# Widening the projection matmul for dt, B and C in the scan stage to a full 128-column stationary operand, with a one-time zero fill of the padding

A Trainium2 kernel in raw Bass, reviewed for correctness before it was run.

## The reference

~~~python
import numpy as np
import jax
import jax.numpy as jnp
def _softmax(x, axis=-1):
    return jax.nn.softmax(x, axis=axis)
def _gelu(x):
    return jax.nn.gelu(x, approximate=True)
def _silu(x):
    return jax.nn.silu(x)
def _sigmoid(x):
    return jax.nn.sigmoid(x)
def _layernorm(x, axis=-1, eps=1e-05):
    m = jnp.mean(x, axis=axis, keepdims=True)
    v = jnp.var(x, axis=axis, keepdims=True)
    return (x - m) / jnp.sqrt(v + eps)
def _scatter_add(tgt, idx, src, axis=0):
    return tgt.at[idx].add(src)
def _segment_sum(src, seg, n):
    return jax.ops.segment_sum(src, seg, n)
kernel_name = 'mk_sandwich_d2_jaxref_r8_1c7667'
def setup_inputs(seed: int=0):
    np.random.seed(seed)
    _w = jnp.asarray
    def _L0_attn_setup():
        import jax, jax.numpy as jnp
        import numpy as np
        B, S, D = (2, 256, 512)
        H = 32
        HD = D // H
        THETA = 10000.0
        def _rope_cos_sin(seq_len, head_dim, theta=THETA):
            inv = 1.0 / theta ** (np.arange(0, head_dim, 2)[:head_dim // 2].astype(np.float32) / head_dim)
            t = np.arange(seq_len)
            f = np.outer(t, inv).astype(np.float32)
            return (jnp.asarray(np.cos(f)), jnp.asarray(np.sin(f)))
        def _apply_rotary(x, cos, sin):
            xr = x.astype(jnp.float32).reshape(*x.shape[:-1], HD // 2, 2)
            x0, x1 = (xr[..., 0], xr[..., 1])
            c = cos[None, :, None, :]
            s = sin[None, :, None, :]
            o0 = x0 * c - x1 * s
            o1 = x0 * s + x1 * c
            return jnp.stack((o0, o1), axis=-1).reshape(*x.shape[:-1], HD)
        key = jax.random.key(seed)
        ks = jax.random.split(key, 5)
        std = 0.02
        return {'x': jax.random.normal(ks[0], (B, S, D), dtype=jnp.float32), 'wq': jax.random.normal(ks[1], (D, D), dtype=jnp.float32) * std, 'wk': jax.random.normal(ks[2], (D, D), dtype=jnp.float32) * std, 'wv': jax.random.normal(ks[3], (D, D), dtype=jnp.float32) * std, 'wo': jax.random.normal(ks[4], (D, D), dtype=jnp.float32) * std}
    _L0_attn_in = _L0_attn_setup()
    def _L0_ffn_setup():
        import jax, jax.numpy as jnp
        import numpy as np
        IN_F = 512
        OUT_F = 512
        N_CLUSTERS = 64
        THRESHOLD = 0.01
        TEMPERATURE = 0.1
        BATCH, SEQ = (4, 256)
        key = jax.random.key(seed)
        k1, k2, k3, k4, k5 = jax.random.split(key, 5)
        s = 1.0 / np.sqrt(IN_F)
        return {'input': jax.random.normal(k1, (BATCH, SEQ, IN_F), dtype=jnp.float32), 'weight': jax.random.normal(k2, (OUT_F, IN_F), dtype=jnp.float32) * s, 'bias': jax.random.uniform(k3, (OUT_F,), dtype=jnp.float32, minval=-s, maxval=s), 'centroids': jax.random.normal(k4, (N_CLUSTERS, IN_F), dtype=jnp.float32) * s, 'assignments': jax.random.randint(k5, (OUT_F,), 0, N_CLUSTERS, dtype=jnp.int32)}
    _L0_ffn_in = _L0_ffn_setup()
    def _L1_attn_setup():
        import jax, jax.numpy as jnp
        import numpy as np
        from jax import lax
        H = 512
        DIN = 1024
        N = 16
        K = 4
        R = 32
        B_SZ = 2
        L = 256
        EPS = 1e-06
        def rmsnorm(x, w):
            return x * lax.rsqrt(jnp.mean(x * x, axis=-1, keepdims=True) + EPS) * w
        def _selective_scan(x, dt, A, Bm, Cm):
            xT = jnp.transpose(x, (2, 0, 1))
            dtT = jnp.transpose(dt, (2, 0, 1))
            BT = jnp.transpose(Bm, (2, 0, 1))
            CT = jnp.transpose(Cm, (2, 0, 1))
            def step(h, inp):
                x_t, dt_t, B_t, C_t = inp
                dA = jnp.exp(dt_t[..., None] * A)
                dBx = dt_t[..., None] * B_t[:, None, :] * x_t[..., None]
                h = dA * h + dBx
                y = jnp.einsum('bdn,bn->bd', h, C_t)
                return (h, y)
            h0 = jnp.zeros((x.shape[0], x.shape[1], A.shape[1]), dtype=x.dtype)
            _, ys = lax.scan(step, h0, (xT, dtT, BT, CT))
            return jnp.transpose(ys, (1, 2, 0))
        key = jax.random.key(seed)
        ks = jax.random.split(key, 8)
        hidden_states = jax.random.normal(ks[0], (B_SZ, L, H), dtype=jnp.float32)
        s = 0.02
        in_proj_w = jax.random.normal(ks[1], (H, 2 * DIN), dtype=jnp.float32) * s
        conv_w = jax.random.normal(ks[2], (DIN, K), dtype=jnp.float32) * 0.2
        conv_b = jax.random.normal(ks[3], (DIN,), dtype=jnp.float32) * 0.02
        x_proj_w = jax.random.normal(ks[4], (R + 2 * N, DIN), dtype=jnp.float32) * s
        dt_proj_w = jax.random.normal(ks[5], (DIN, R), dtype=jnp.float32) * s
        dt_bias = jax.random.normal(ks[6], (DIN,), dtype=jnp.float32) * 0.5 - 4.0
        A_log = jnp.log(jnp.broadcast_to(jnp.arange(1, N + 1, dtype=jnp.float32)[None, :], (DIN, N)))
        D_param = jnp.ones((DIN,), dtype=jnp.float32)
        out_proj_w = jax.random.normal(ks[7], (H, DIN), dtype=jnp.float32) * s
        dt_ln_w = jnp.ones((R,), dtype=jnp.float32)
        B_ln_w = jnp.ones((N,), dtype=jnp.float32)
        C_ln_w = jnp.ones((N,), dtype=jnp.float32)
        return dict(hidden_states=hidden_states, in_proj_w=in_proj_w, conv_w=conv_w, conv_b=conv_b, x_proj_w=x_proj_w, dt_proj_w=dt_proj_w, dt_bias=dt_bias, A_log=A_log, D_param=D_param, out_proj_w=out_proj_w, dt_ln_w=dt_ln_w, B_ln_w=B_ln_w, C_ln_w=C_ln_w)
    _L1_attn_in = _L1_attn_setup()
    def _L1_ffn_setup():
        import jax, jax.numpy as jnp
        import numpy as np
        B, S, D_IN, D_OUT = (2, 256, 512, 512)
        E, K, R = (8, 2, 16)
        SCALING = 32.0 / 16.0
        key = jax.random.key(seed)
        ks = jax.random.split(key, 6)
        x = jax.random.normal(ks[0], (B, S, D_IN), dtype=jnp.float32)
        gate_w = jax.random.normal(ks[1], (E, D_IN), dtype=jnp.float32) * 0.02
        base_w = jax.random.normal(ks[2], (D_OUT, D_IN), dtype=jnp.float32) * 0.02
        base_b = jax.random.normal(ks[3], (D_OUT,), dtype=jnp.float32) * 0.02
        lora_A = jax.random.normal(ks[4], (E, R, D_IN), dtype=jnp.float32) * 0.02
        lora_B = jax.random.normal(ks[5], (E, D_OUT, R), dtype=jnp.float32) * 0.02
        return {'x': x, 'gate_w': gate_w, 'base_w': base_w, 'base_b': base_b, 'lora_A': lora_A, 'lora_B': lora_B}
    _L1_ffn_in = _L1_ffn_setup()
    _d = {'L0_attn_x': _L0_attn_in['x'], 'L0_attn_wq': _L0_attn_in['wq'], 'L0_attn_wk': _L0_attn_in['wk'], 'L0_attn_wv': _L0_attn_in['wv'], 'L0_attn_wo': _L0_attn_in['wo'], 'L0_ffn_weight': _L0_ffn_in['weight'], 'L0_ffn_bias': _L0_ffn_in['bias'], 'L0_ffn_centroids': _L0_ffn_in['centroids'], 'L0_ffn_assignments': _L0_ffn_in['assignments'], 'L1_attn_in_proj_w': _L1_attn_in['in_proj_w'], 'L1_attn_conv_w': _L1_attn_in['conv_w'], 'L1_attn_conv_b': _L1_attn_in['conv_b'], 'L1_attn_x_proj_w': _L1_attn_in['x_proj_w'], 'L1_attn_dt_proj_w': _L1_attn_in['dt_proj_w'], 'L1_attn_dt_bias': _L1_attn_in['dt_bias'], 'L1_attn_A_log': _L1_attn_in['A_log'], 'L1_attn_D_param': _L1_attn_in['D_param'], 'L1_attn_out_proj_w': _L1_attn_in['out_proj_w'], 'L1_attn_dt_ln_w': _L1_attn_in['dt_ln_w'], 'L1_attn_B_ln_w': _L1_attn_in['B_ln_w'], 'L1_attn_C_ln_w': _L1_attn_in['C_ln_w'], 'L1_ffn_gate_w': _L1_ffn_in['gate_w'], 'L1_ffn_base_w': _L1_ffn_in['base_w'], 'L1_ffn_base_b': _L1_ffn_in['base_b'], 'L1_ffn_lora_A': _L1_ffn_in['lora_A'], 'L1_ffn_lora_B': _L1_ffn_in['lora_B']}
    _x0 = _d['L0_attn_x']
    _d['L0_attn_x'] = jax.random.normal(jax.random.fold_in(jax.random.key(seed), 1), (2, 1024, 512), dtype=_x0.dtype)
    del _x0
    return _d
def reference(L0_attn_x, L0_attn_wq, L0_attn_wk, L0_attn_wv, L0_attn_wo, L0_ffn_weight, L0_ffn_bias, L0_ffn_centroids, L0_ffn_assignments, L1_attn_in_proj_w, L1_attn_conv_w, L1_attn_conv_b, L1_attn_x_proj_w, L1_attn_dt_proj_w, L1_attn_dt_bias, L1_attn_A_log, L1_attn_D_param, L1_attn_out_proj_w, L1_attn_dt_ln_w, L1_attn_B_ln_w, L1_attn_C_ln_w, L1_ffn_gate_w, L1_ffn_base_w, L1_ffn_base_b, L1_ffn_lora_A, L1_ffn_lora_B):
    def _L0_attn_ref(x, wq, wk, wv, wo):
        import jax, jax.numpy as jnp
        import numpy as np
        B, S, D = (2, 256, 512)
        H = 32
        HD = D // H
        THETA = 10000.0
        def _rope_cos_sin(seq_len, head_dim, theta=THETA):
            inv = 1.0 / theta ** (np.arange(0, head_dim, 2)[:head_dim // 2].astype(np.float32) / head_dim)
            t = np.arange(seq_len)
            f = np.outer(t, inv).astype(np.float32)
            return (jnp.asarray(np.cos(f)), jnp.asarray(np.sin(f)))
        def _apply_rotary(x, cos, sin):
            xr = x.astype(jnp.float32).reshape(*x.shape[:-1], HD // 2, 2)
            x0, x1 = (xr[..., 0], xr[..., 1])
            c = cos[None, :, None, :]
            s = sin[None, :, None, :]
            o0 = x0 * c - x1 * s
            o1 = x0 * s + x1 * c
            return jnp.stack((o0, o1), axis=-1).reshape(*x.shape[:-1], HD)
        b, s, d = x.shape
        q = (x @ wq).reshape(b, s, H, HD)
        k = (x @ wk).reshape(b, s, H, HD)
        v = (x @ wv).reshape(b, s, H, HD)
        cos, sin = _rope_cos_sin(s, HD)
        q = _apply_rotary(q, cos, sin)
        k = _apply_rotary(k, cos, sin)
        scale = 1.0 / jnp.sqrt(jnp.float32(HD))
        scores = jnp.einsum('bqhd,bkhd->bhqk', q, k) * scale
        causal = jnp.tril(jnp.ones((s, s), dtype=bool))
        scores = jnp.where(causal[None, None], scores, jnp.finfo(scores.dtype).min)
        probs = jax.nn.softmax(scores, axis=-1)
        out = jnp.einsum('bhqk,bkhd->bqhd', probs, v).reshape(b, s, d)
        return out @ wo
    def _L0_ffn_ref(input, weight, bias, centroids, assignments):
        import jax, jax.numpy as jnp
        import numpy as np
        IN_F = 512
        OUT_F = 512
        N_CLUSTERS = 64
        THRESHOLD = 0.01
        TEMPERATURE = 0.1
        BATCH, SEQ = (4, 256)
        shape = input.shape
        x = input.reshape(-1, shape[-1])
        dots = jax.nn.softmax(x @ centroids.T / TEMPERATURE, axis=-1)
        hits = dots > THRESHOLD
        query_sel = jnp.any(hits, axis=1)
        cluster_sel = jnp.any(hits, axis=0)
        row_sel = cluster_sel[assignments]
        dense = x @ weight.T + bias
        out = jnp.where(query_sel[:, None] & row_sel[None, :], dense, jnp.zeros((), dense.dtype))
        return out.reshape(*shape[:-1], -1)
    def _L1_attn_ref(hidden_states, in_proj_w, conv_w, conv_b, x_proj_w, dt_proj_w, dt_bias, A_log, D_param, out_proj_w, dt_ln_w, B_ln_w, C_ln_w):
        import jax, jax.numpy as jnp
        import numpy as np
        from jax import lax
        H = 512
        DIN = 1024
        N = 16
        K = 4
        R = 32
        B_SZ = 2
        L = 256
        EPS = 1e-06
        def rmsnorm(x, w):
            return x * lax.rsqrt(jnp.mean(x * x, axis=-1, keepdims=True) + EPS) * w
        def _selective_scan(x, dt, A, Bm, Cm):
            xT = jnp.transpose(x, (2, 0, 1))
            dtT = jnp.transpose(dt, (2, 0, 1))
            BT = jnp.transpose(Bm, (2, 0, 1))
            CT = jnp.transpose(Cm, (2, 0, 1))
            def step(h, inp):
                x_t, dt_t, B_t, C_t = inp
                dA = jnp.exp(dt_t[..., None] * A)
                dBx = dt_t[..., None] * B_t[:, None, :] * x_t[..., None]
                h = dA * h + dBx
                y = jnp.einsum('bdn,bn->bd', h, C_t)
                return (h, y)
            h0 = jnp.zeros((x.shape[0], x.shape[1], A.shape[1]), dtype=x.dtype)
            _, ys = lax.scan(step, h0, (xT, dtT, BT, CT))
            return jnp.transpose(ys, (1, 2, 0))
        proj = hidden_states @ in_proj_w
        x, z = jnp.split(proj, 2, axis=-1)
        x = jnp.transpose(x, (0, 2, 1))
        z = jnp.transpose(z, (0, 2, 1))
        Lq = x.shape[-1]
        xp = jnp.pad(x, ((0, 0), (0, 0), (K - 1, 0)))
        xc = conv_b[None, :, None]
        for k in range(K):
            xc = xc + conv_w[None, :, k:k + 1] * xp[:, :, k:k + Lq]
        xc = jax.nn.silu(xc)
        ssm_p = jnp.einsum('bdl,ed->ble', xc, x_proj_w)
        dt_r = rmsnorm(ssm_p[..., :R], dt_ln_w)
        Bm = rmsnorm(ssm_p[..., R:R + N], B_ln_w)
        Cm = rmsnorm(ssm_p[..., R + N:], C_ln_w)
        dt = jnp.einsum('blr,dr->bdl', dt_r, dt_proj_w)
        dt = jax.nn.softplus(dt + dt_bias[None, :, None])
        A = -jnp.exp(A_log)
        Bm = jnp.transpose(Bm, (0, 2, 1))
        Cm = jnp.transpose(Cm, (0, 2, 1))
        ys = _selective_scan(xc, dt, A, Bm, Cm)
        y = (ys + D_param[None, :, None] * xc) * jax.nn.silu(z)
        return jnp.einsum('bdl,hd->blh', y, out_proj_w)
    def _L1_ffn_ref(x, gate_w, base_w, base_b, lora_A, lora_B):
        import jax, jax.numpy as jnp
        import numpy as np
        B, S, D_IN, D_OUT = (2, 256, 512, 512)
        E, K, R = (8, 2, 16)
        SCALING = 32.0 / 16.0
        gate_logits = jnp.einsum('bsd,ed->bse', x, gate_w)
        weights, selected = jax.lax.top_k(gate_logits, K)
        weights = jax.nn.softmax(weights.astype(jnp.float32), axis=2).astype(x.dtype)
        result = jnp.einsum('bsd,od->bso', x, base_w) + base_b
        w_full = jnp.sum(jax.nn.one_hot(selected, E, dtype=x.dtype) * weights[..., None], axis=2)
        low = jnp.einsum('bsd,erd->ebsr', x, lora_A)
        lora_out = jnp.einsum('ebsr,eor,bse->bso', low, lora_B, w_full)
        result = result + SCALING * lora_out
        return result
    x = L0_attn_x
    x = x + _layernorm(_L0_attn_ref(_layernorm(x, axis=-1), L0_attn_wq, L0_attn_wk, L0_attn_wv, L0_attn_wo), axis=-1)
    x = x + _layernorm(_L0_ffn_ref(_layernorm(x, axis=-1), L0_ffn_weight, L0_ffn_bias, L0_ffn_centroids, L0_ffn_assignments), axis=-1)
    x = x + _layernorm(_L1_attn_ref(_layernorm(x, axis=-1), L1_attn_in_proj_w, L1_attn_conv_w, L1_attn_conv_b, L1_attn_x_proj_w, L1_attn_dt_proj_w, L1_attn_dt_bias, L1_attn_A_log, L1_attn_D_param, L1_attn_out_proj_w, L1_attn_dt_ln_w, L1_attn_B_ln_w, L1_attn_C_ln_w), axis=-1)
    x = x + _layernorm(_L1_ffn_ref(_layernorm(x, axis=-1), L1_ffn_gate_w, L1_ffn_base_w, L1_ffn_base_b, L1_ffn_lora_A, L1_ffn_lora_B), axis=-1)
    return x
_drawn_inputs = setup_inputs
def setup_inputs(seed=0):
    import zlib
    import numpy as np
    out = dict(_drawn_inputs(seed))
    spreads = {'L1_attn_D_param': (1.0, 0.2),
     'L1_attn_dt_ln_w': (1.0, 0.6),
     'L1_attn_B_ln_w': (1.0, 0.2),
     'L1_attn_C_ln_w': (1.0, 0.547)}
    factors = {'L0_ffn_bias': 2.945, 'L1_attn_dt_proj_w': 4.483, 'L1_ffn_base_b': 2.984}
    for name, (base, spread) in spreads.items():
        noise = np.random.default_rng([zlib.crc32(name.encode()), seed]).standard_normal(out[name].shape)
        drawn = base * np.exp(spread * noise) if base else spread * noise
        out[name] = jnp.asarray(drawn.astype(out[name].dtype))
    for name, factor in factors.items():
        out[name] = (out[name] * factor).astype(out[name].dtype)
    return out
~~~

## The kernel before

This version passed the check below.

Parts that the change does not touch are left out, as marked.

~~~python
from collections import namedtuple
from contextlib import ExitStack
import concourse.bass as bass
from concourse import mybir
ALU = mybir.AluOpType
ACT = mybir.ActivationFunctionType
AX = mybir.AxisListType
F32 = mybir.dt.float32
BF16 = mybir.dt.bfloat16
I32 = mybir.dt.int32
ds = bass.ds
P = 128
D = 512
KC = D // P
B = 2
S = 1024
ST = S // P
BLK = 512
NB = B * S // BLK
TB = BLK // P
H = 32
HD = D // H
HH = H // 2
HC = HH * HD
QH = 4
NQ = HH // QH
GH = P // HD
NSPLIT = 6
OUTS = QH + 1
QK = NSPLIT * HD
Q_PARTS = (0, 0, 0, 1, 1, 2)
K_PARTS = (0, 1, 2, 0, 1, 0)
VW = 32
LN_EPS = 1e-5
def semaphores(nc, ctx, stage, names):
    return namedtuple(stage, names)(*(ctx.enter_context(nc.semaphore(f"{stage}_{name}")) for name in names.split()))
# ... lines 37 to 42 left out
SCORE_UNITS = [(j, h, k) for j, k in enumerate((1, 1, 1, 1, 2, 2, 4, 4)) for h in range(0, QH, k)]
VALUE_UNITS = [(j, half) for j in range(ST) for half in range(j // TB, 2)]
MAX_UNITS = [(i, p, h, k) for i, ks in enumerate(((4,), (2,), (1,), (1,), (1, 4), (1, 2), (1, 1), (1, 1)))
             for p, k in enumerate(ks) for h in range(0, QH, k)]
ORDER = "SMMSMSMMSMSMMSMWMMSSMWMMSSMMWMSMSMWMMSWMMSSMMWMSMSMWMSMMWSTSWMSMMWMSMWMWM"
EARLY = ORDER[ORDER.index("T"):].count("M")
NW = len(VALUE_UNITS)
NMAX = len(MAX_UNITS) + 1
NPROJ = 2 * 2 * 2 + ST
RD = NPROJ
RDQ = len(SCORE_UNITS) + 2
COPY_AFTER = (VALUE_UNITS.index((TB - 1, 0)), NW - 1)
# ... lines 55 to 64 left out
READS = reads_behind()
LAST_SCORE = [max(u for u, (j, h, k) in enumerate(SCORE_UNITS) if j == t) for t in range(ST)]
BESIDE = 12
# ... lines 68 to 77 left out
def attention_stage(nc, ctx, ps, ident_f, x, w_qkv, rope, ident, masks, att_o, att_l):
    with ExitStack() as mem:
        def sb(name, shape, dt=F32):
            return mem.enter_context(nc.sbuf_tensor(name, shape, dt))
# ... lines 82 to 113 left out
        scratch = nc.dram_tensor("split_parts", (2, 3, GH, HD, S), BF16, kind="Internal").ap()
# ... lines 115 to 142 left out
        with nc.Fori(0, B) as b:
            with nc.Block() as block:
# ... lines 145 to 167 left out
                def _(act):
# ... lines 169 to 174 left out
                    for t in range(ST):
                        act.wait_ge(n.tr, t + 1)
                        act.activation(xnT[:, :, t * P:t * P + P],
                                       ps[:, t % 4, :].rearrange("p (c n) -> p c n", c=KC), ACT.Copy).then_inc(n.ev, 1)
                @block.tensor
                def _(pe):
# ... lines 181 to 187 left out
            with nc.Fori(0, 2) as hf:
                units = [(w, g, tb) for g in range(2) for w in (1, 0) for tb in range(2)]
                NU = len(units)
                rep, kept = (a.rep0, a.rep1), (a.kept0, a.kept1)
                with nc.Block() as block:
# ... lines 193 to 335 left out
                    def _(act):
                        def take(u):
                            act.wait_ge(a.proj, u + 1)
                            if u < NU:
                                if u >= 2:
                                    act.wait_ge(a.swap, u - 1)
                                act.activation(q_raw[:, u % 2, :], ps[:, 2 + u % 4, :], ACT.Copy,
                                               scale=HD ** -0.5 if units[u][0] == 0 else 1.0).then_inc(a.act_rd, 1)
                            else:
                                act.activation(vh[:, u - NU, :, 0:HD],
                                               ps[:, 2 + u % 4, 0:HC].rearrange("p (h d) -> p h d", d=HD),
                                               ACT.Copy).then_inc(a.act_rd, 1)
                        take(0)
                        for u in range(NU):
                            take(u + 1)
                            act.wait_ge(a.rot, u + 1)
                            if u >= 2:
                                act.wait_ge(kept[u % 2], 16 * (u // 2))
                            act.activation(parts[:, u % 2, 0, :], q_rot[:, u % 2, :], ACT.Copy).then_inc(a.hi, 1)
                            act.wait_ge(a.rest, u + 1)
                            act.activation(parts[:, u % 2, 1, :], q_rest[:, u % 2, :], ACT.Copy).then_inc(a.mid, 1)
                        for u in range(NU + 1, NPROJ):
                            take(u)
                        def exps(q, u):
                            first = isinstance(q, int) and q == 0
                            j, h, heads = SCORE_UNITS[u]
                            w = S - j * P
                            if j >= 2:
                                act.wait_ge(a.pv, q * NW + VALUE_UNITS.index((j - 2, 1)) + 1)
                            elif not first:
                                act.wait_ge(a.pv, q * NW + j - 1)
                            act.wait_ge(a.scores, q * len(SCORE_UNITS) + u + 1)
# ... lines 368 to 376 left out
                        def quad(q):
                            first = isinstance(q, int) and q == 0
                            s, w = 0, 0
                            for what in ORDER:
# ... lines 381 to 383 left out
                                elif what == "W":
                                    if w in COPY_AFTER:
                                        half = COPY_AFTER.index(w)
                                        act.wait_ge(a.pv, q * NW + w + 1)
                                        if half == 0 and not first:
                                            act.wait_ge(a.out, q * (16 * OUTS))
                                        act.activation(o_sb[:, BLK * half:BLK * half + BLK], o_ps[:, BLK * half:BLK * half + BLK],
                                                       ACT.Copy).then_inc(a.act_rd, 1)
                                    w += 1
                        quad(0)
# ... lines 394 to 477 left out
NC = 64
HIT = 0.01
TEMPERATURE = 0.1
def dense_stage(nc, ctx, ps, keep, x1, dn, x, att_o, att_l, wo, w_dense, w_cent, bias,
# ... lines 482 to 485 left out
    T = B * ST
    with ExitStack() as mem:
        def sb(name, shape, dt=F32):
            return mem.enter_context(nc.sbuf_tensor(name, shape, dt))
# ... lines 490 to 507 left out
        with nc.Block() as block:
# ... lines 509 to 578 left out
            def _(act):
# ... lines 580 to 588 left out
                for i in range(T + 4):
# ... lines 590 to 603 left out
                    if 0 <= t < T:
# ... lines 605 to 607 left out
                        act.activation(xnT[:, t % 4, :, :].rearrange("p c n -> p (c n)"), ps[:, 2 + t % 2, :],
                                       ACT.Copy).then_inc(s.ev, 1)
            @block.gpsimd
            def _(pool):
# ... lines 612 to 682 left out
DI = 1024
MT = DI // P
NS = 16
RK = 32
CONV = 4
NX = RK + 2 * NS
RMS_EPS = 1e-6
ROWS_AT_ONCE = 4
NBC = 2 * NS // ROWS_AT_ONCE
X2_LAG = 5
RING = 4
SPB = S // BLK
def tile(t, m):
    return t[:, m, :] if isinstance(m, int) else t[:, ds(m, 1), :].rearrange("p a n -> p (a n)")
def col(t, m, n=None):
    if n is not None:
        return tile(t, m)[:, n:n + 1]
    return t[:, m:m + 1] if isinstance(m, int) else t[:, ds(m, 1)]
def scan_weights(nc, ctx, t):
    def sb(name, shape, dt=F32):
        return ctx.enter_context(nc.sbuf_tensor(name, shape, dt))
    w = namedtuple("weights", "cw cb xw nw mean dtw na dp")(
        sb("cw", [P, MT, CONV]), sb("cb", [P, MT]), sb("xw", [P, MT, NX]), sb("nw", [NX, 1]), sb("mean", [NX, NX]),
        sb("dtw", [RK + 1, DI]), sb("na", [P, MT, NS]), sb("dp", [P, MT]))
    return w, ((w.cw[:], t["L1_attn_conv_w"].rearrange("(m p) k -> p m k", p=P)),
               (w.cb[:], t["conv_b"]),
               (w.xw[:], t["w_x"].rearrange("(m p) n -> p m n", p=P)),
               (w.nw[:], t["norm_w"]),
               (w.mean[:], t["mean"]),
               (w.dtw[:], t["w_dt"]),
               (w.na[:], t["L1_attn_A_log"].rearrange("(m p) n -> p m n", p=P)),
               (w.dp[:], t["d_skip"]))
def scan_stage(nc, ctx, ps, keep, work, xnT, weights_in, w_in, bc, x2_out, y_out):
    r = semaphores(nc, ctx, "r", "a neg dt_ones")
    i1 = semaphores(nc, ctx, "n", "masked st1 ag1 ln1 rs1 up x2 st2 ag2 ln2 rs2 xn tr ev store")
    s = semaphores(nc, ctx, "m", "wx0 wx1 wz0 wz1 px padded head tap conv xc pz zs xw_sel xp sq mean lnx rsx "
                   "dt_in bc_sb bc_out dtm dt_sel skip_sel ab ex lg dts u skip da dbx h carry hc ys gate y0 y1")
    bc_load = [ctx.enter_context(nc.semaphore(f"m_bc{i}")) for i in range(NBC)]
    wx, wz, y_store = (s.wx0, s.wx1), (s.wz0, s.wz1), (s.y0, s.y1)
    PY, PX, PZ, PDT, PXP, PMEAN = 0, (2, 7), 3, 4, 5, 6
    with ExitStack() as mem:
        def sb(name, shape, dt=F32):
            return mem.enter_context(nc.sbuf_tensor(name, shape, dt))
        cw, cb, xw, nw, mean, dtw, na, dp = weights_in
        skip = sb("skip", [P, 2, P])
        dtm_w = sb("dtm_w", [RK + 1, 2, P])
        conv_carry = sb("conv_carry", [P, MT, CONV - 1])
        state = sb("state", [P, MT, NS])
        x2 = work[:, 0:B * ST, :]
        dn = work[:, B * ST:2 * B * ST, :]
        bcb = work
        xc = sb("xc", [P, MT, BLK])
        sz = sb("sz", [P, MT, BLK])
        dts = sb("dts", [P, 2, BLK])
        u = sb("u", [P, 2, BLK])
        soft = keep.rows
        wxr = sb("wxr", [P, 2, KC, P])
        wzr = sb("wzr", [P, 2, KC, P])
        pad = sb("pad", [P, 2, BLK + CONV - 1])
        acc = sb("acc", [P, 2, BLK])
        xw_one = sb("xw_one", [P, 2, NX])
        dtT = sb("dtT", [RK + 1, BLK])
        bcT = sb("bcT", [NX, BLK])
        da = sb("da", [P, RING, BLK])
        dbx = sb("dbx", [P, RING, BLK])
        hs = sb("hs", [P, RING, BLK])
        hc = sb("hc", [P, RING, BLK])
        yo = sb("yo", [P, 2, BLK])
        T2 = B * ST
        st1, mv1, ln1, rs1 = sb("n_st1", [P, T2, 6]), sb("n_mv1", [P, T2, 2]), sb("n_ln1", [P, T2]), sb("n_rs1", [P, T2])
        st2, mv2, ln2, rs2 = sb("n_st2", [P, T2, 6]), sb("n_mv2", [P, T2, 2]), sb("n_ln2", [P, T2]), sb("n_rs2", [P, T2])
        up, xn = da[:, 0:2, :], dbx[:, 0:2, :]
        def turns(eng, k, turn):
            apart = 3 if k == 0 else 1
            for m in range(apart):
                turn(k, m, m % 2)
            with eng.Fori(0, (MT - 1 - apart) // 2) as i:
                for step in range(2):
                    turn(k, i * 2 + (apart + step), (apart + step) % 2)
            turn(k, MT - 1, 1)
        def start(x2_tile, turn):
            m = 0
            for i in range(T2 + X2_LAG):
                x2_tile(i)
                if i >= TB + X2_LAG - 1 and (i - TB - X2_LAG + 1) % 2 == 0:
                    turn(-1, m, m % 2)
                    m += 1
            for m in range(m, MT):
                turn(-1, m, m % 2)
        def kind(k, m):
            first, last = isinstance(m, int) and m == 0, isinstance(m, int) and m == MT - 1
            return k >= 0, k < NB - 1, (k >= 0 if first else k < NB - 1), first, last
        with nc.Block() as block:
            @block.sync
            def _(sp):
                def load(k, m, par):
                    T = k * MT + m
                    _, px, pz, first, _ = kind(k, m)
                    if px:
                        if from_on(T + MT, 2):
                            sp.wait_ge(s.px, T + MT - 1)
                        sp.dma_start(wxr[:, par, :, :], weight_tile(m)).then_inc(wx[par], 16)
                    if pz:
                        if from_on(T + MT - 1, 2):
                            sp.wait_ge(s.pz, T + MT - 2)
                        sp.dma_start(wzr[:, 1 - par, :, :], weight_tile(2 * MT - 1 if first else m + (MT - 1))).then_inc(wz[1 - par], 16)
                def weight_tile(i):
                    return w_in[i] if isinstance(i, int) else w_in[ds(i, 1), :, :, :].rearrange("a p c n -> (a p) c n")
                def turn(k, m, par):
                    scans, px, _, first, last = kind(k, m)
                    if last and px:
                        load(k + 1, 0, 0)
# ... lines 795 to 800 left out
                def store(k, m, par):
                    first = isinstance(m, int) and m == 0
                    sp.wait_ge(s.gate, k * MT + m)
                    kb, mb = (k - 1, MT - 1) if first else (k, m - 1)
                    dst = y_out[kb, :, mb, :] if isinstance(mb, int) else y_out[kb, :, ds(mb, 1), :].rearrange("p a n -> p (a n)")
                    sp.dma_start(dst, yo[:, 1 - par, :]).then_inc(y_store[1 - par], 16)
                def broadcast(j):
# ... lines 808 to 810 left out
                    if j:
                        for q in bc_load:
                            sp.wait_ge(q, 16 * j)
                    sp.dma_start(bc[:, :], bcT[RK:NX, :]).then_inc(s.bc_out, 16)
                    sp.wait_ge(s.bc_out, 16 * (j + 1))
                    for i in range(NBC):
# ... lines 817 to 837 left out
            def _(pe):
                def project_x(k, m, par, c):
                    T = k * MT + m
# ... lines 841 to 846 left out
                            pe.wait_ge(s.padded, T + MT - 1)
                    mm = pe.matmul(ps[:, PX[par], :], wxr[:, par, c, :], xnT[:, c, (k + 1) * BLK:(k + 2) * BLK],
                                   start=(c == 0), stop=(c == KC - 1))
                    if c == KC - 1:
                        mm.then_inc(s.px, 1)
                def project_z(k, m, par, c):
                    T = k * MT + m
                    first = kind(k, m)[3]
                    j = k if first else k + 1
                    if c == 0:
                        pe.wait_ge(wz[1 - par], weights_z(k, m, par))
                        if from_on(T + MT - 1, 1):
                            pe.wait_ge(s.zs, T + MT - 1)
                    mm = pe.matmul(ps[:, PZ, :], wzr[:, 1 - par, c, :], xnT[:, c, j * BLK:(j + 1) * BLK],
                                   start=(c == 0), stop=(c == KC - 1))
                    if c == KC - 1:
                        mm.then_inc(s.pz, 1)
                def step_sizes(q, par, first):
                    if from_on(q, 1):
                        pe.wait_ge(s.dts, q)
                    if first:
                        pe.wait_ge(s.dt_in, q // MT + 1)
                    pe.wait_ge(s.dt_sel, q + 1)
                    pe.matmul(ps[:, PDT, :], dtm_w[:, par, :], dtT[:], start=True, stop=True).then_inc(s.dtm, 1)
                def turn(k, m, par):
                    T = k * MT + m
                    scans, px, pz, first, last = kind(k, m)
                    if scans:
                        if from_on(T, 2):
                            pe.wait_ge(s.gate, T - 1)
                        pe.wait_ge(s.skip_sel, T + 1)
                        pe.matmul(ps[:, PY + par, :], skip[:, par, :], tile(xc, m), start=True, stop=False).then_inc(s.skip, 1)
                    for n in range(NS):
                        for c in ((n,) if not last else (2 * n, 2 * n + 1)):
                            if px and c < KC:
                                project_x(k, m, par, c)
                        c = n - (NS - KC if last else KC + 1)
                        if pz and 0 <= c < KC:
                            project_z(k, m, par, c)
                        if scans and not last and n == KC:
                            step_sizes(T + 1, 1 - par, False)
                        if px and n == (9 if last else NS - 1):
                            pe.wait_ge(s.xc, T + MT + 1)
                            pe.wait_ge(s.xw_sel, T + MT + 1)
                            if first and scans:
                                pe.wait_ge(s.dt_in, k + 1)
                                pe.wait_ge(s.bc_sb, k + 1)
                            pe.matmul(ps[0:NX, PXP, :], xw_one[:, par, :], tile(xc, m), start=first, stop=last).then_inc(s.xp, 1)
                        if last and px and n == 10:
                            pe.wait_ge(s.sq, k + 2)
                            pe.matmul(ps[0:NX, PMEAN, :], mean[:], soft[0:NX, :], start=True, stop=True).then_inc(s.mean, 1)
                        if last and px and n == 12:
                            step_sizes(T + 1, 0, True)
                        if scans:
                            pe.wait_ge(s.hc, T * NS + n + 1)
                            pe.matmul(ps[:, PY + par, :], keep.ident[:], hc[:, n % RING, :],
                                      start=False, stop=(n == NS - 1)).then_inc(s.ys, 1)
                def x2_tile(i):
                    t = i - X2_LAG
                    if 0 <= t < T2:
                        pe.wait_ge(i1.xn, t + 1)
                        if t >= 2:
                            pe.wait_ge(i1.ev, t - 1)
                        for k in range(KC):
                            mm = pe.transpose(ps[:, PY + t % 2, k * P:k * P + P], xn[:, t % 2, k * P:k * P + P], keep.ident[:])
                        mm.then_inc(i1.tr, 1)
                start(x2_tile, turn)
                pe.wait_ge(i1.ev, T2)
                for k in range(NB):
                    turns(pe, k, turn)
            @block.scalar
            def _(act):
                def take_x(k, m, par):
                    U = (k + 1) * MT + m
                    act.wait_ge(s.px, U + 1)
                    if from_on(U, 2):
                        act.wait_ge(s.conv, CONV * (U - 1))
                        act.wait_ge(s.xc, U - 1)
                    act.activation(pad[:, par, CONV - 1:], ps[:, PX[par], :], ACT.Copy).then_inc(s.padded, 1)
                    act.activation(acc[:, par, :], ps[:, PX[par], :], ACT.Identity, bias=col(cb, m),
                                   scale=col(cw, m, CONV - 1)).then_inc(s.tap, 1)
                def silu_z(T, m):
                    act.wait_ge(s.pz, T + MT)
                    if from_on(T, 1):
                        act.wait_ge(s.gate, T)
                    act.activation(tile(sz, m), ps[:, PZ, :], ACT.Silu).then_inc(s.zs, 1)
                def silus(k, m, par):
                    T = k * MT + m
                    scans, px, pz, first, last = kind(k, m)
                    if px:
                        act.wait_ge(s.conv, CONV * (T + MT + 1))
                        if scans:
                            act.wait_ge(s.skip, T + 1)
                            act.wait_ge(s.u, T + 1)
                        act.activation(tile(xc, m), acc[:, par, :], ACT.Silu).then_inc(s.xc, 1)
                    if pz and not last:
                        silu_z(T, MT - 1 if first else m - 1)
                    if px or pz:
                        act.preload_act_table_set("natural_log_exp_and_others")
                def select(q, m, par):
                    if from_on(q, 2):
                        act.wait_ge(s.dtm, q - 1)
                        act.wait_ge(s.skip, q - 1)
                    act.activation(dtm_w[:, par, :], dtw[:, m * P:m * P + P] if isinstance(m, int)
                                   else dtw[:, ds(m * P, P)], ACT.Copy).then_inc(s.dt_sel, 1)
                    act.activation(skip[:, par, :], keep.ident[:], ACT.Copy, scale=col(dp, m)).then_inc(s.skip_sel, 1)
                def softplus(q):
                    act.wait_ge(s.dtm, q + 1)
                    if from_on(q, 1):
                        act.wait_ge(s.dts, q)
                    act.activation(soft[:], ps[:, PDT, :], ACT.Abs).then_inc(s.ab, 1)
                    act.wait_ge(s.ab, q + 1)
                    act.activation(soft[:], soft[:], ACT.Exp, scale=-1.0).then_inc(s.ex, 1)
                    act.wait_ge(s.ex, q + 1)
                    act.activation(soft[:], soft[:], ACT.Ln, bias=1.0).then_inc(s.lg, 1)
                def keep_state(T, m, n):
                    act.wait_ge(s.h, T * NS + n + 1)
                    act.activation(col(state, m, n), hs[:, n % RING, BLK - 1:BLK], ACT.Copy).then_inc(s.carry, 1)
                def turn(k, m, par):
                    T = k * MT + m
                    scans, px, pz, first, last = kind(k, m)
                    for n in range(NS):
                        if first and scans and n == 4:
                            silu_z(T - 1, MT - 2)
                            act.preload_act_table_set("natural_log_exp_and_others")
                        if px and n == (8 if last else 9):
                            take_x(k, m, par)
                        if n == 5 and (scans and not last or last and px):
                            select(T + 1, 0 if last else m + 1, 1 - par)
                        if n == (10 if last else 14):
                            silus(k, m, par)
                        if scans and not last and n == 10:
                            softplus(T + 1)
                        if px and n == 5:
                            if from_on(T + MT, 2):
                                act.wait_ge(s.xp, T + MT - 1)
                            act.activation(xw_one[:, par, :], tile(xw, m), ACT.Copy).then_inc(s.xw_sel, 1)
                        if last and px and n == 11:
                            act.wait_ge(s.xp, (k + 2) * MT)
                            act.activation(soft[0:NX, :], ps[0:NX, PXP, :], ACT.Square).then_inc(s.sq, 1)
                        if last and px and n == 13:
                            act.wait_ge(s.mean, k + 2)
                            act.activation(soft[0:NX, :], ps[0:NX, PMEAN, :], ACT.Ln, bias=RMS_EPS).then_inc(s.lnx, 1)
                            act.wait_ge(s.lnx, k + 2)
                            act.activation(soft[0:NX, :], soft[0:NX, :], ACT.Exp, scale=-0.5).then_inc(s.rsx, 1)
                        if last and px and n == 15:
                            act.wait_ge(s.dt_in, k + 2)
                            act.wait_ge(s.bc_sb, k + 2)
                            softplus(T + 1)
                        if scans:
                            if n == 0:
                                act.wait_ge(s.dts, T + 1)
                            if n >= RING or from_on(T, 1):
                                act.wait_ge(s.h, T * NS + n + 1 - RING)
                            act.activation(da[:, n % RING, :], dts[:, par, :], ACT.Exp,
                                           scale=col(na, m, n)).then_inc(s.da, 1)
                            if n < RING - 1:
                                if keeps((k - 1) if first else k) and from_on(T, 1):
                                    keep_state(T - 1, MT - 1 if first else m - 1, NS + n + 1 - RING)
                            elif keeps(k):
                                keep_state(T, m, n + 1 - RING)
                def x2_tile(i):
                    if i < T2:
                        layernorm_tail(act, mv1, ln1, rs1, i, i1.ag1, i1.ln1, i1.rs1, i + 1)
                    t = i - 3
                    if 0 <= t < T2:
                        layernorm_tail(act, mv2, ln2, rs2, t, i1.ag2, i1.ln2, i1.rs2, t + 1)
                    t = i - X2_LAG
                    if 0 <= t < T2:
                        act.wait_ge(i1.tr, t + 1)
                        act.activation(xnT[:, :, t * P:t * P + P], ps[:, PY + t % 2, :].rearrange("p (c n) -> p c n", c=KC),
                                       ACT.Copy).then_inc(i1.ev, 1)
                act.preload_act_table_set("natural_log_exp_and_others")
                act.activation(na[:], na[:], ACT.Exp).then_inc(r.a, 1)
                start(x2_tile, turn)
                act.wait_ge(r.neg, 1)
                for k in range(NB):
                    turns(act, k, turn)
            @block.gpsimd
            def _(pool):
                def drive(q, m, par):
                    pool.wait_ge(s.dts, q + 1)
                    if from_on(q, 2):
                        pool.wait_ge(s.dbx, (q - 1) * NS)
                    pool.tensor_tensor(u[:, par, :], dts[:, par, :], tile(xc, m), ALU.mult).then_inc(s.u, 1)
                def turn(k, m, par):
                    T = k * MT + m
                    scans, px, pz, first, last = kind(k, m)
                    if scans:
                        for n in range(NS):
                            pool.wait_ge(s.h, T * NS + n + 1)
                            if first and n % ROWS_AT_ONCE == 0:
                                pool.wait_ge(bc_load[2 * (n // ROWS_AT_ONCE) + 1], 16 * (k + 1))
                            if n >= RING or from_on(T, 1):
                                pool.wait_ge(s.ys, T * NS + n + 1 - RING)
                            pool.tensor_tensor(hc[:, n % RING, :], hs[:, n % RING, :], bcb[:, NS + n, :],
                                               ALU.mult).then_inc(s.hc, 1)
                            if not last and n == 11:
                                drive(T + 1, m + 1, 1 - par)
                            if last and px and n == 14:
                                next_block(k)
                    elif last and px:
                        next_block(k)
                def next_block(k):
                    pool.wait_ge(s.xc, (k + 2) * MT)
                    drive((k + 1) * MT, 0, 0)
                def x2_tile(i):
                    t = i - 1
                    if 0 <= t < T2:
                        pool.wait_ge(i1.up, t + 1)
                        pool.tensor_tensor(x2[:, t, :], x2[:, t, :], up[:, t % 2, :], ALU.add).then_inc(i1.x2, 1)
                pool.memset(dtT[RK:RK + 1, :], 1.0).then_inc(r.dt_ones, 1)
                pool.wait_ge(r.dt_ones, 1)
                start(x2_tile, turn)
                for k in range(NB):
                    turns(pool, k, turn)
            @block.vector
            def _(dve):
                def head(k, m, par):
                    U = (k + 1) * MT + m
                    if from_on(U, 2):
                        dve.wait_ge(s.conv, CONV * (U - 1))
                    if (k + 1) % SPB == 0:
                        dve.memset(pad[:, par, 0:CONV - 1], 0.0).then_inc(s.head, 1)
                    else:
                        dve.tensor_copy(pad[:, par, 0:CONV - 1], tile(conv_carry, m)).then_inc(s.head, 1)
                def tap(k, m, par, i):
                    U = (k + 1) * MT + m
                    if i == 0:
                        dve.wait_ge(s.padded, U + 1)
                        dve.wait_ge(s.tap, U + 1)
                        dve.wait_ge(s.head, U + 1)
                    else:
                        dve.wait_ge(s.conv, CONV * U + i)
                    dve.scalar_tensor_tensor(acc[:, par, :], pad[:, par, i:i + BLK], col(cw, m, i), acc[:, par, :],
                                             ALU.mult, ALU.add).then_inc(s.conv, 1)
                    if i == CONV - 2:
                        dve.tensor_copy(tile(conv_carry, m), pad[:, par, BLK:BLK + CONV - 1]).then_inc(s.conv, 1)
                def steps(q, par):
                    dve.wait_ge(s.lg, q + 1)
                    if from_on(q, 2):
                        dve.wait_ge(s.da, (q - 1) * NS)
                        dve.wait_ge(s.u, q - 1)
                    dve.scalar_tensor_tensor(dts[:, par, :], ps[:, PDT, :], 0.0, soft[:], ALU.max, ALU.add).then_inc(s.dts, 1)
                def gate(T, m, par):
                    dve.wait_ge(s.ys, (T + 1) * NS)
                    dve.wait_ge(s.zs, T + 1)
                    if from_on(T, 2):
                        dve.wait_ge(y_store[par], 8 * (T - par))
                    dve.tensor_tensor(yo[:, par, :], ps[:, PY + par, :], tile(sz, m), ALU.mult).then_inc(s.gate, 1)
                def rms(k, lo, hi, out, used, count, done):
                    dve.wait_ge(s.rsx, k + 2)
                    if k >= 0:
                        dve.wait_ge(used, count)
                    dve.scalar_tensor_tensor(out[lo:hi, :], ps[lo:hi, PXP, :], nw[lo:hi, 0:1], soft[lo:hi, :],
                                             ALU.mult, ALU.mult).then_inc(done, 1)
                def drive(k, m, par, n):
                    T = k * MT + m
                    if kind(k, m)[3] and n % ROWS_AT_ONCE == 0:
                        dve.wait_ge(bc_load[2 * (n // ROWS_AT_ONCE)], 16 * (k + 1))
                    if n >= RING or from_on(T, 1):
# ... lines 1108 to 1110 left out
                def turn(k, m, par):
                    T = k * MT + m
                    scans, px, pz, first, last = kind(k, m)
                    zero_start = k % SPB == 0
                    for n in range(NS):
# ... lines 1116 to 1132 left out
                        if scans and n == 2 and from_on(T, 1):
                            gate(T - 1, MT - 1 if first else m - 1, 1 - par)
                        at = 6 if last else 7
                        if px and at <= n < at + CONV - 1:
# ... lines 1137 to 1139 left out
                        if last and px and n == 11:
                            rms(k, RK, NX, bcT, s.bc_out, 16 * (k + 1), s.bc_sb)
                        if last and px and n == 12:
                            rms(k, 0, RK, dtT, s.dtm, (k + 1) * MT, s.dt_in)
# ... lines 1144 to 1187 left out
def carried(k, m, n):
    first = isinstance(m, int) and m == 0
    if not keeps((k - 1) if first and n < RING else k):
        return None
    return k // SPB * (SPB - 1) * MT * NS + (k % SPB * MT + m) * NS + n + 1 - RING
NE = 8
RE = 16
SCALING = 2.0
NL = NE * RE
def out_stage(nc, ctx, ps, keep, x2_in, y_in, w_out, w_gate_low, w_base, base_b, w_up, expert_ids, out):
# ... lines 1198 to 1200 left out
    T = B * ST
    with ExitStack() as mem:
        def sb(name, shape, dt=F32):
            return mem.enter_context(nc.sbuf_tensor(name, shape, dt))
# ... lines 1205 to 1232 left out
        with nc.Block() as block:
# ... lines 1234 to 1310 left out
            def _(act):
                act.preload_act_table_set("natural_log_exp_and_others")
                for i in range(T + 4):
# ... lines 1314 to 1323 left out
                    if 0 <= t < T:
                        act.wait_ge(s.tr, t + 1)
                        act.activation(xnT[:, t % 4, :, :].rearrange("p c n -> p (c n)"), ps[:, 2, :], ACT.Copy).then_inc(s.ev, 1)
                    t = i - 2
                    if 0 <= t < T:
                        act.wait_ge(s.ltr, t + 1)
                        if t >= 2:
                            act.wait_ge(s.base, t - 1)
                        act.activation(lowT[:, t % 2, :], ps[:, 6, 0:P], ACT.Copy).then_inc(s.lev, 1)
                    if i < T:
                        layernorm_tail(act, mv2, ln2, rs2, i, s.ag2, s.ln2, s.rs2, i + 1)
# ... lines 1335 to 1426 left out
_W = ["L0_attn_x", "w_qkv", "L0_attn_wo", "w_dense", "w_cent", "L0_ffn_bias", "L0_ffn_assignments", "w_in",
# ... lines 1428 to 1433 left out
def two_layers(nc, t, out):
    def scratch(name, shape):
        return nc.dram_tensor(name, shape, F32, kind="Internal").ap()
# ... lines 1437 to 1439 left out
    with ExitStack() as ctx:
        ps = ctx.enter_context(nc.psum_tensor("ps", [P, 8, 512], F32))
        ident = ctx.enter_context(nc.sbuf_tensor("identity", [P, P], F32))
        run(attention_stage, nc, ps, ident, t["L0_attn_x"], t["w_qkv"], t["rope"], t["ident"], t["masks"], att_o, att_l)
        with ExitStack() as mem:
            def sb(name, shape):
                return mem.enter_context(nc.sbuf_tensor(name, shape, F32))
# ... lines 1447 to 1464 left out
def kernel(**inputs):
# ... lines 1466 to 1492 left out
    t["expert_ids"] = np.tile(np.arange(NE, dtype=np.float32), (P, 1))
    nc = _bacc.Bacc("TRN2", target_bir_lowering=False, num_devices=1)
    arrays, aps = {}, {}
    for name in _W:
        a = np.ascontiguousarray(t[name])
        arrays[f"in_{name}"] = a
        aps[name] = nc.dram_tensor(f"in_{name}", a.shape, _mybir.dt.from_np(a.dtype), kind="ExternalInput").ap()
    out = nc.dram_tensor("out_0", (NB, BLK, D), F32, kind="ExternalOutput").ap()
# ... lines 1501 to 1504 left out
~~~

## The change

The projection that yields dt, B and C has 64 output rows, so its stationary operand filled only half the columns of the PE array. The change pads each half of `xw_one` to 128 columns and lets the matmul write all 128 partitions of its PSUM bank. GpSimd zeroes the padding once at the start. ScalarE then refreshes only the first 64 columns for each channel tile, after waiting for the fill.

~~~diff
--- before.py
+++ after.py
@@ -739,9 +739,9 @@
         wxr = sb("wxr", [P, 2, KC, P])
         wzr = sb("wzr", [P, 2, KC, P])
         pad = sb("pad", [P, 2, BLK + CONV - 1])
         acc = sb("acc", [P, 2, BLK])
-        xw_one = sb("xw_one", [P, 2, NX])
+        xw_one = sb("xw_one", [P, 2, P])
         dtT = sb("dtT", [RK + 1, BLK])
         bcT = sb("bcT", [NX, BLK])
         da = sb("da", [P, RING, BLK])
         dbx = sb("dbx", [P, RING, BLK])
@@ -890,9 +890,9 @@
                             pe.wait_ge(s.xw_sel, T + MT + 1)
                             if first and scans:
                                 pe.wait_ge(s.dt_in, k + 1)
                                 pe.wait_ge(s.bc_sb, k + 1)
-                            pe.matmul(ps[0:NX, PXP, :], xw_one[:, par, :], tile(xc, m), start=first, stop=last).then_inc(s.xp, 1)
+                            pe.matmul(ps[:, PXP, :], xw_one[:, par, :], tile(xc, m), start=first, stop=last).then_inc(s.xp, 1)
                         if last and px and n == 10:
                             pe.wait_ge(s.sq, k + 2)
                             pe.matmul(ps[0:NX, PMEAN, :], mean[:], soft[0:NX, :], start=True, stop=True).then_inc(s.mean, 1)
                         if last and px and n == 12:
@@ -977,11 +977,13 @@
                             silus(k, m, par)
                         if scans and not last and n == 10:
                             softplus(T + 1)
                         if px and n == 5:
+                            if k < 0 and first:
+                                act.wait_ge(r.dt_ones, 2)
                             if from_on(T + MT, 2):
                                 act.wait_ge(s.xp, T + MT - 1)
-                            act.activation(xw_one[:, par, :], tile(xw, m), ACT.Copy).then_inc(s.xw_sel, 1)
+                            act.activation(xw_one[:, par, 0:NX], tile(xw, m), ACT.Copy).then_inc(s.xw_sel, 1)
                         if last and px and n == 11:
                             act.wait_ge(s.xp, (k + 2) * MT)
                             act.activation(soft[0:NX, :], ps[0:NX, PXP, :], ACT.Square).then_inc(s.sq, 1)
                         if last and px and n == 13:
@@ -1056,8 +1058,10 @@
                         pool.wait_ge(i1.up, t + 1)
                         pool.tensor_tensor(x2[:, t, :], x2[:, t, :], up[:, t % 2, :], ALU.add).then_inc(i1.x2, 1)
                 pool.memset(dtT[RK:RK + 1, :], 1.0).then_inc(r.dt_ones, 1)
                 pool.wait_ge(r.dt_ones, 1)
+                pool.memset(xw_one[:], 0.0).then_inc(r.dt_ones, 1)
+                pool.wait_ge(r.dt_ones, 2)
                 start(x2_tile, turn)
                 for k in range(NB):
                     turns(pool, k, turn)
             @block.vector
~~~

## The check

The check is the build for the chip, then a run in the instruction-level simulator with its race detector on. The run must end, and the outputs must be finite and agree with the reference within bounds. The ways it can end:

A. it passes
B. a data race: two accesses to the same memory (SBUF, PSUM or DRAM) that nothing orders, a PSUM bank conflict among them
C. a semaphore race: a wait that different increments can meet, or an increment or clear that is not ordered with a wait and can change what the wait sees
D. deadlock or hang: instructions wait on each other for ever, whether the build finds the cycle, the simulator stops, or the run times out
E. NaN or inf turns up in an output or on the way
F. wrong values: finite, but they differ from the reference by more than the check allows
G. a read of memory that was never written or still holds another tile's data, or an access out of bounds
H. the build refuses the kernel: no space, an operand or instruction that the hardware rules do not allow, or a check of the builder such as low-precision accumulation
I. the chip stops the program with an error

## The review, before the run

**Zero fill against ScalarE's writes.** The memset covers all of `xw_one[:]`, so it overlaps the columns ScalarE writes and must come first.
- ScalarE takes `act.wait_ge(r.dt_ones, 2)` under `k < 0 and first`, inside `if px and n == 5`. `start` calls `turn(-1, 0, 0)` with Python integers, and `kind(-1, 0)` gives px true and first true. The wait is therefore emitted once, before the first write.
- The parity-1 half is first written in `turn(-1, 1, 1)`, later in ScalarE's own order. Both halves are covered.

**Zero fill against PE's reads.** PE now reads columns 64..127, which only the memset writes.
- The chain is memset, `dt_ones` at 2, ScalarE's wait, the Copy, `xw_sel`, then `pe.wait_ge(s.xw_sel, T + MT + 1)`. It is transitive but complete.
- The fill is `[P, 2, P]`, so no column of either half stays unwritten. Later copies touch only `0:NX`, so the zeros persist.

**Semaphore `r.dt_ones`.** The first memset raises it to 1, Pool waits for 1, the second memset raises it to 2, and Pool waits for 2.
- The increments are serial, so the wait for 1 can be met only by the first and the wait for 2 needs both.
- Any undisplayed `wait_ge` for 1 still holds, because the value only grows.

**Deadlock.** Pool's two memsets stand before `start` and depend on no other engine. ScalarE's new wait is always met.

**Reuse of `xw_one`.** Before an overwrite, `act.wait_ge(s.xp, T + MT - 1)` requires the matmul from two tiles back to be finished. At U = 2 that is `xp >= 1`, the parity-0 matmul of tile 0. The counts of `xp` and `xw_sel` are unchanged.

**PSUM bank 5.** The output grows from partitions 0..63 to 0..127.
- The stage's banks are PY 0/1, PX 2/7, PZ 3, PDT 4, PXP 5 and PMEAN 6. Nothing else in the stage uses the upper half of bank 5.
- The page "PSUM — Partial Sum Buffer" in the Trainium skill says a starting matmul clears the written-bits of the bank in the quadrants it writes. That now means all four, and only this accumulation group lives there.
- `start=first, stop=last` still covers eight matmuls over the same 128 partitions.
- The next block's first matmul waits for `s.dt_in` and `s.bc_sb` at k+1, so VectorE's reads of the old sums are done. ScalarE's Square precedes those reads through `sq`, `mean` and `rsx`.

**Shapes.** The stationary operand is [128,128], the moving operand [128,512] and the output [128,512], which is one fp32 bank. The Copy is [P,64] to [P,64] for integer and dynamic `m` alike.

**Numerics.** Rows 0..63 are the same dot products. Rows 64..127 are zero times finite `xc`, and no one reads them: Square and `rms` stop at `NX`.

**SBUF space, the place of least trust.** The change adds 2·64·4 = 512 bytes per partition.
- The stage's own tensors now come to about 103,288 bytes: `xc` and `sz` 32,768; the four rings 32,768; the rest smaller.
- `work` adds at least 65,536, `xnT` 32,768 if fp32, the scan weights 7,108, the identity 512 and `keep.rows` 2,048. The total is about 211,260.
- The skill's "SBUF — State Buffer" page puts the usable space near 208 KiB, which is 212,992 bytes. About 1.7 KB remains for alignment, constants and any field of `keep` not shown.
- Alignment of `nw` and `pad` costs only tens of bytes. It fits unless undisplayed allocations exceed that remainder.

All ordering suspicions close on a quoted wait. The space count rests on code that is left out.

Chances: A 87%, B 3%, C 1%, D 1%, E 0.5%, F 1%, G 0.5%, H 5.5%, I 0.5%.
Forecast: A.

## The result

The version passed the check.

## An earlier try

An earlier version of this change failed with a data race:

~~~text
RaceCondition: Serialization hazard (Pool instruction with Q7 core 0 writing SBUF partitions 32-47 then Pool instruction with Q7 core 2 writing SBUF partitions 32-47): the earlier instruction is Pool instruction #74 and engine Pool is only synchronized with Pool instructions through #73 when the current instruction issues; two Q7 cores both reading, or both writing, the same 16 SBUF partitions at the same time can corrupt data and hang the Pool engine (seen on trn2 hardware). Make the Pool engine wait for the earlier instruction's completion before it issues the current one.
Earlier instruction:
I-9438 :  PL Memset out=[dt.float32@dtT_set+16384:[[512, 1], [1, 512]]] mode=Const constant=1065353216  update:S[r_dt_ones]++1
Current instruction:
I-9439 :  PL Memset out=[dt.float32@xw_one_set:[[256, 128], [1, 256]]] mode=Const constant=0  update:S[r_dt_ones]++1
~~~

From that version to this one:

~~~diff
--- before.py
+++ after.py
@@ -1052,18 +1052,19 @@
                 def next_block(k):
                     pool.wait_ge(s.xc, (k + 2) * MT)
                     drive((k + 1) * MT, 0, 0)
                 def x2_tile(i):
                     t = i - 1
                     if 0 <= t < T2:
                         pool.wait_ge(i1.up, t + 1)
                         pool.tensor_tensor(x2[:, t, :], x2[:, t, :], up[:, t % 2, :], ALU.add).then_inc(i1.x2, 1)
                 pool.memset(dtT[RK:RK + 1, :], 1.0).then_inc(r.dt_ones, 1)
+                pool.wait_ge(r.dt_ones, 1)
                 pool.memset(xw_one[:], 0.0).then_inc(r.dt_ones, 1)
                 pool.wait_ge(r.dt_ones, 2)
                 start(x2_tile, turn)
                 for k in range(NB):
                     turns(pool, k, turn)
             @block.vector
             def _(dve):
                 def head(k, m, par):
                     U = (k + 1) * MT + m
~~~

## Which parts matter

Each of these was run through the same check:

- the change without its part at lines 894 to 894 (from `pe.matmul(ps[0:NX, PXP, :], xw_one[:, par, :], tile(xc, m), start=firs`) of the kernel before: was refused by the build ("AssertionError: matmul output partition dimension mismatch: expected 128 (lhsT free dimension), but got 64 /   line 837, in scan_stage: @block.tensor /   line 913, in _: start(x2_tile, turn)")
- the change without its part at lines 981 to 983 (from `if from_on(T + MT, 2):`) of the kernel before: was refused by the build ("AssertionError: activation free size mismatch: AP[0] has 128 elements per partition, AP[1] has 64 elements per partition /   line 917, in scan_stage: @block.scalar /   line 1021, in _: start(x2_tile, turn)")
- the change without its part at lines 1060 to 1060 (from `start(x2_tile, turn)`) of the kernel before: deadlocked ("DeadlockException: Deadlock detected! / simulate(): machine quiescent with 25 timeline(s) still parked — deadlock: /   core 0 I-10976: parked on SemWait { wait: SyncWait { sync_type: semaphore, id: 205, ant_name: Some("m_padded"), wait_mode: sem_ge_imm, wait_value: Some(1), wait_reg: None }, receive_overhead_ns: 11 }")

## Why

The riskiest place is the pair of Pool memsets, and an earlier try decides it. That try issued `pool.memset(dtT[RK:RK + 1, :], 1.0)` and `pool.memset(xw_one[:], 0.0)` with nothing between them, and failed with a race.

The two memsets write different tensors and share no byte. The first covers one row of `dtT`: the printed offset 16384 is 32·512, so partition 32. The second covers all 128 partitions. The message has Q7 core 0 writing partitions 32-47 for the first and core 2 writing them for the second, so program order on Pool was not enough.

Now `pool.wait_ge(r.dt_ones, 1)` stands between them. Only the first memset can have raised the semaphore to 1 there, so it is complete before the second issues. Raising the wait to 2 and leaving it after both memsets was the slip.

**Zero fill against ScalarE.** The memset covers the columns that ScalarE fills, so it must land first. `act.wait_ge(r.dt_ones, 2)` is emitted once, in `turn(-1, 0, 0)` at n = 5, before the first Copy into `xw_one[:, par, 0:NX]`. Later copies, parity 1 included, follow in ScalarE's order.

The run without the Pool part shows that this wait is live. With that part gone, `r.dt_ones` stops at 1. In ScalarE's code order the wait is at n = 5, and `take_x`, which raises `s.padded`, is at n = 9 of the same turn. ScalarE is the holder: it never gets there, so a waiter for `m_padded` ≥ 1 stays parked. That value fits VectorE's first `tap`, `dve.wait_ge(s.padded, U + 1)` with U = 0, though the message names no engine. A version with the memset but without ScalarE's wait was not run, so its need is not shown. By the printed code the fill probably comes first even then: Pool waits for 2 before `start`, so its additions into `x2` follow the fill, and ScalarE waits for `i1.tr` in `x2_tile` before `turn(-1, 0, 0)`. The VectorE steps that link `i1.x2` to `i1.xn` are left out.

**Zero fill against PE.** PE reads columns 64..127, which only the memset writes. It waits for `s.xw_sel`, raised by a Copy that itself follows the wait for 2. The chain is transitive and the race detector accepted it.

**Shapes.** Two runs show that the parts go together. The old matmul output was refused: "expected 128 (lhsT free dimension), but got 64". The old Copy was refused because its output had 128 elements per partition and its input 64.

**PSUM bank 5.** All eight matmuls of a block now write the same 128 partitions, with `start=first, stop=last`. No other displayed access in the stage uses the bank's upper half. Before the next block's first matmul, PE waits for `s.dt_in` and `s.bc_sb` at k + 1. Those are raised by VectorE's reads of the old sums, which follow ScalarE's Square through `sq`, `mean` and `rsx`.

**Numbers.** Output row j depends only on weight column j, so rows 0..63 are unchanged. Rows 64..127 are zero and unread, since Square and `rms` stop at `NX`.

**Space.** The build accepted the extra 512 bytes per partition.

The evidence does not settle whether the check needs the zeros themselves, because the run without the fill stopped at the deadlock. Pool's `pool.wait_ge(r.dt_ones, 2)` was not tested alone, and no run shows a gain in time.

## On a chip

The Trainium skill's "GPSIMD Engine Reference" says that consecutive Pool instructions are no barrier between the Q7 cores and that stale reads were measured on trn2; the race message adds that two cores writing the same 16 partitions can corrupt data and hang Pool. By the code the wait between the memsets closes that hazard, but no chip run is shown, and neither is any timing of the wider matmul.

## The review in hindsight

The forecast was right. The deciding steps were the chain "memset, `dt_ones` at 2, ScalarE's wait, the Copy, `xw_sel`" and the closing of bank 5 through `s.dt_in` and `s.bc_sb`. The run without the fill shows that ScalarE's wait needs the second increment; it does not show that the order of fill and Copy rests on that wait alone.

There is one real flaw. The review took the wait between the memsets only as semaphore bookkeeping: "The increments are serial, so the wait for 1 can be met only by the first". It never asked what that wait protects. The earlier try shows that it carries the version: without it, two Q7 cores write partitions 32-47 with no order between them.

The code had the clue. `dtT[RK:RK + 1, :]` starts at partition 32 and `xw_one[:]` at partition 0, and the race message shows the two instructions laid over the cores differently. "All ordering suspicions close on a quoted wait" was therefore true but had skipped this hazard.

The place of least trust was the space count, which the build settled. On the evidence shown, the pair of Pool instructions was the more fragile place.

## What to carry to other kernels

When a GpSimd instruction is added next to another one, compare their start partitions as well as their bytes. When a one-time fill overlaps what another engine refreshes, check that the first refresh is ordered after the fill, for example by a wait for the fill's own increment. When a stationary operand is widened, change the matmul output and the copy that fills it together.
